# A change to a kernel

A Trainium2 kernel in Tile for eight cores. Each change is traced through the code before it is run; then its result is given, and at the end why.

## The inputs

From the reference program:

~~~python
kernel_name = 'mk_metaformer_d1_conv_nhwc768_r4_41262d'
~~~

The reference program's inputs, by name, type and shape, before any split over the cores:

~~~text
x: bfloat16 [4, 32, 32, 192]
L0_conv_Wq: bfloat16 [192, 192]
L0_conv_bq: bfloat16 [192]
L0_conv_Wk: bfloat16 [192, 192]
L0_conv_bk: bfloat16 [192]
L0_conv_Wv: bfloat16 [192, 192]
L0_conv_bv: bfloat16 [192]
L0_conv_Wp: bfloat16 [192, 192]
L0_conv_bp: bfloat16 [192]
L0_conv_rel_h: bfloat16 [63, 16]
L0_conv_rel_w: bfloat16 [63, 16]
L0_ffn_w1: bfloat16 [768, 192]
L0_ffn_b1: bfloat16 [768]
L0_ffn_alpha_w1: bfloat16 [768]
L0_ffn_alpha_a1: bfloat16 [192]
L0_ffn_w2: bfloat16 [192, 768]
L0_ffn_b2: bfloat16 [192]
L0_ffn_alpha_w2: bfloat16 [192]
L0_ffn_alpha_a2: bfloat16 [768]
~~~

## The kernel

This version passes the check below.

~~~python
import concourse.bass as bass
from concourse import mybir
F32 = mybir.dt.float32
BF = mybir.dt.bfloat16
I8 = mybir.dt.int8
I32 = mybir.dt.int32
ACT = mybir.ActivationFunctionType
OP = mybir.AluOpType
AX = mybir.AxisListType
ET = mybir.EngineType
def input_shard_spec():
    return {"x": (("core_a", "core_b"), None, None, None)}
def win(ap, dims):
    return bass.AP(ap.tensor, ap.offset, [list(ap.ap[0])] + [list(d) for d in dims])
def kernel(tc, ins, outs):
    nc = tc.nc
    pe, dve, act, pool = nc.tensor, nc.vector, nc.scalar, nc.gpsimd
    from contextlib import ExitStack
    with ExitStack() as es:
        sb = es.enter_context(tc.tile_pool(name="sb", bufs=1))
        wk = es.enter_context(tc.tile_pool(name="wk", bufs=2))
        pp = es.enter_context(tc.tile_pool(name="pp", bufs=8))
        psM = es.enter_context(tc.tile_pool(name="psM", bufs=1, space=bass.MemoryType.PSUM))
        Mb = psM.tile([128, 512], F32, name="Mb")
        Ob = psM.tile([128, 512], F32, name="Ob")
        def M_view(rows, dt, *dims):
            n = 1
            for d in dims:
                n *= d
            v = Mb[0:rows, :] if dt == F32 else Mb[0:rows, :].bitcast(dt)
            names = "abc"[:len(dims)]
            return v[:, 0:n].rearrange(f"p ({' '.join(names)}) -> p {' '.join(names)}", **dict(zip(names, dims)))
        es.enter_context(tc.manual_schedule(engines={ET.PE, ET.Activation, ET.DVE}))
        xin = ins["x"].rearrange("b h w c -> (b h w) c")
        x = sb.tile([128, 8, 192], BF, name="x")
        xv = xin.rearrange("(p j) c -> p j c", j=8)
        nc.sync.dma_start(out=x[:, 0:4, :], in_=xv[:, 0:4, :])
        nc.scalar.dma_start(out=x[:, 4:8, :], in_=xv[:, 4:8, :])
        act.preload_act_table_set("natural_log_exp_and_others")
        def cload(name, shape, src, eng=nc.sync):
            t = sb.tile(shape, BF, name=name)
            eng.dma_start(out=t[:], in_=src)
            return t
        wq_s = cload("wq_s", [96, 2, 192], ins["L0_conv_Wq"].rearrange("(k p) n -> p k n", p=96))
        rel_s = sb.tile([63, 2, 16], BF, name="rel_s")
        nc.sync.dma_start(out=rel_s[:, 0, :], in_=ins["L0_conv_rel_w"][:, :])
        nc.sync.dma_start(out=rel_s[:, 1, :], in_=ins["L0_conv_rel_h"][:, :])
        wk_s = cload("wk_s", [96, 2, 192], ins["L0_conv_Wk"].rearrange("(k p) n -> p k n", p=96))
        ppid = nc.tensor.partition_id()
        phalf = pe.snap((ppid % 2) * 512)
        poff = pe.snap(16 - (ppid % 2) * 16)
        warm = sb.tile([128, 512], BF, name="warm")
        dve.memset(warm[:].bitcast(I32), 0)
        wqp = sb.tile([128, 2, 12, 32], BF, name="wqp")
        wkp = sb.tile([128, 2, 12, 32], BF, name="wkp")
        wv = sb.tile([128, 2, 192], BF, name="wv")
        dve.memset(wqp[:].bitcast(I32), 0)
        nc.sync.dma_start(out=wqp[112:113, 1, :, 0:16], in_=ins["L0_conv_bq"].rearrange("(o h c) -> o h c", o=1, c=16))
        dve.memset(wv[96:128, 1, :].bitcast(I32), 0)
        nc.sync.dma_start(out=wv[0:96], in_=ins["L0_conv_Wv"].rearrange("(k p) n -> p k n", p=96))
        nc.sync.dma_start(out=wv[112:113, 1, :], in_=ins["L0_conv_bv"][None, :])
        io = sb.tile([128, 128], I32, name="io")
        pool.iota(io[:], [[1, 128]], base=128, channel_multiplier=-1)
        ioj = sb.tile([63, 63], I32, name="ioj")
        pool.iota(ioj[:], [[1, 63]], base=0, channel_multiplier=1)
        pool.memset(wkp[:].bitcast(I32), 0)
        rhw = sb.tile([63, 2, 4, 128], BF, name="rhw")
        pool.memset(rhw[:].bitcast(I32), 0)
        xnT = sb.tile([128, 2, 1024], BF, name="xnT")
        ident = sb.tile([128, 128], BF, name="ident")
        dve.tensor_single_scalar(ident[:], io[:], 128.0, OP.is_equal)
        j62 = sb.tile([63, 63], BF, name="j62")
        dve.tensor_single_scalar(j62[:], ioj[:], 62.0, OP.is_equal)
        io2 = sb.tile([128, 128], I32, name="io2")
        dve.tensor_single_scalar(io2[:], io[:], 31, OP.bitwise_and)
        i32t = sb.tile([128, 128], BF, name="i32t")
        dve.tensor_single_scalar(i32t[:], io2[:], 0.0, OP.is_equal)
        wbh = sb.tile([128, 32, 4, 32], BF, name="wbh")
        idv = ident[:].rearrange("p (h c) -> p h c", c=32)[:, :, 0:16].unsqueeze(1).to_broadcast([128, 16, 4, 16])
        dve.tensor_copy(wbh[:, 0:16, :, 0:16], idv)
        e112 = sb.tile([128, 1], F32, name="e112")
        dve.tensor_copy(e112[:], ident[:, 112:113])
        xc = xnT[96:128, 1, :].rearrange("p (r a w) -> p r a w", r=2, a=16)
        idk = ident[96:128, 96:112]
        eps6 = sb.tile([128, 1], F32, name="eps6")
        dve.memset(eps6[:], 1e-6)
        eps5 = sb.tile([128, 1], F32, name="eps5")
        dve.memset(eps5[:], 1e-5)
        spid = nc.sync.partition_id()
        shalf = spid % 2
        xo = sb.tile([128, 2, 2, 192], BF, name="xo")
        nc.sync.dma_start(out=xo[:], in_=xin[bass.ds(shalf * 512, 512), :].rearrange("(c p j) n -> p c j n", c=2, j=2))
        w1 = cload("w1", [128, 6, 192], ins["L0_ffn_w1"].rearrange("(p k) c -> p k c", k=6))
        w2 = cload("w2", [96, 2, 768], ins["L0_ffn_w2"].rearrange("(p k) n -> p k n", k=2))
        aw1 = cload("aw1", [128, 6], ins["L0_ffn_alpha_w1"].rearrange("(p k) -> p k", k=6))
        b1 = cload("b1", [128, 6], ins["L0_ffn_b1"].rearrange("(p k) -> p k", k=6))
        aw2 = cload("aw2", [96, 2], ins["L0_ffn_alpha_w2"].rearrange("(p k) -> p k", k=2))
        def bload(name, n):
            return cload(name, [128, n], ins[name][None, :].to_broadcast([128, n]))
        wp = sb.tile([128, 3, 192], BF, name="wp")
        pool.memset(wp[:].bitcast(I32), 0)
        for h in range(4):
            nc.sync.dma_start(out=wp[32 * h:32 * h + 16, :, :],
                              in_=ins["L0_conv_Wp"].rearrange("(g h c) n -> h c g n", h=4, c=16)[h])
        bp = bload("L0_conv_bp", 192)
        b2 = bload("L0_ffn_b2", 192)
        aw2b = bload("L0_ffn_alpha_w2", 192)
        aa1 = bload("L0_ffn_alpha_a1", 192)
        aa2 = bload("L0_ffn_alpha_a2", 768)
        psP = tc.tile_pool(name="psP", bufs=1, space=bass.MemoryType.PSUM)
        pP = psP.__enter__()
        def P_tile(i, shape=(128, 512), dt=F32):
            return pP.tile(list(shape), dt, name=f"P{i}", tag=f"P{i}")
        def warmup(n, w=512):
            for i in range(n):
                pe.matmul(Ob[:, 0:w], lhsT=warm[:, 0:128], rhs=warm[:, 0:w], start=True, stop=True)
        warmup(10)
        for h in range(4):
            pool.tensor_copy(rhw[:, :, h, 32 * h:32 * h + 16], rel_s[:])
        pool.tensor_copy(wqp[0:96, :, :, 0:16], wq_s[:].rearrange("p k (h c) -> p k h c", c=16))
        pool.tensor_copy(wkp[0:96, :, :, 0:16], wk_s[:].rearrange("p k (h c) -> p k h c", c=16))
        pool.tensor_scalar(wkp[96:128, 1, :, 16:32], idk.unsqueeze(1).to_broadcast([32, 12, 16]), 4.0, None, OP.mult)
        pool.tensor_copy(wbh[:, 16:32, :, 0:16], idv)
        trw = sb.tile([128, 4, 64], BF, name="trw")
        trh = sb.tile([128, 4, 48], BF, name="trh")
        wbw = sb.tile([128, 32, 128], BF, name="wbw")
        def rel_tables():
            tt = P_tile(4)
            tw = tt[:, 0:256].rearrange("p (h a) -> p h a", a=64)
            th = tt[:, 256:448].rearrange("p (h a) -> p h a", a=48)
            for h in range(4):
                pe.matmul(tw[:, h, 0:63], lhsT=rhw[:, 0, h, :], rhs=j62[:], start=True, stop=True)
            for h in range(4):
                pe.matmul(th[:, h, 0:47], lhsT=rhw[:, 1, h, :], rhs=j62[:, bass.ds(poff, 47)], start=True, stop=True)
            act.copy(trh[:, :, 0:47], th[:, :, 0:47])
            act.copy(trw[:, :, 0:63], tw[:, :, 0:63])
            for h in range(4):
                pool.tensor_copy(wbh[:, :, h, 16:32], win(trh[:, h, 0:1], [[1, 32], [1, 16]]))
        def rel_windows(h):
            dve.tensor_copy(wbw[:, :, 32 * h:32 * h + 32], win(trw[:, h, 0:1], [[1, 32], [1, 32]]))
        def ln_tiles(n, name):
            return (sb.tile([128, n, 6], F32, name="st" + name), sb.tile([128, n, 2], F32, name="mv" + name),
                    sb.tile([128, 3, n], F32, name="rn" + name))
        def ln_stats(L, src, js):
            for j in js:
                dve.bn_stats(L[0][:, j, :], src(j))
            for j in js:
                dve.bn_aggr(L[1][:, j, :], L[0][:, j:j + 1, :])
        def ln_rstd(L, eps):
            act.activation(L[2][:, 0], L[1][:, :, 1], ACT.Ln, bias=eps[:])
            act.activation(L[2][:, 1], L[2][:, 0], ACT.Exp, scale=-0.5)
        def ln_shift(L, extra=None):
            rs, nb = L[2][:, 1], L[2][:, 2]
            if extra is not None:
                dve.tensor_scalar(rs, rs, extra, None, OP.mult)
            dve.scalar_tensor_tensor(nb, L[1][:, :, 0], -1.0, rs, OP.mult, OP.mult)
            return rs, nb
        xn = sb.tile([128, 8, 192], BF, name="xn")
        xnTv = xnT[0:96].rearrange("c k (p j) -> c k j p", j=8)
        LA = [ln_tiles(4, f"a{q}") for q in range(2)]
        def norm_x(q, jj, eng):
            rs, nb = LA[q][2][:, 1], LA[q][2][:, 2]
            j = 4 * q + jj
            if eng is act:
                act.activation(xn[:, j, :], x[:, j, :], ACT.Identity, bias=nb[:, jj:jj + 1], scale=rs[:, jj:jj + 1])
            else:
                dve.tensor_scalar(xn[:, j, :], x[:, j, :], rs[:, jj:jj + 1], nb[:, jj:jj + 1], OP.mult, OP.add)
        def transpose_x(tp, q, jj):
            for k in range(2):
                pe.transpose(tp[k][:, jj, :], xn[:, 4 * q + jj, 96 * k:96 * k + 96], ident[:])
        ln_stats(LA[0], lambda j: x[:, j, :], range(4))
        dve.tensor_scalar(xc, idk.unsqueeze(1).unsqueeze(3).to_broadcast([32, 2, 16, 32]), e112[96:128, :], None, OP.add)
        ln_rstd(LA[0], eps6)
        rel_tables()
        ln_stats(LA[1], lambda j: x[:, 4 + j, :], range(2))
        ln_shift(LA[0])
        tp0 = [P_tile(i, (96, 4, 128), BF) for i in (0, 1)]
        tp1 = [P_tile(i, (96, 4, 128), BF) for i in (2, 3)]
        norm_x(0, 3, act)
        for jj in range(2):
            norm_x(0, jj, dve)
        ln_stats(LA[1], lambda j: x[:, 4 + j, :], range(2, 4))
        ln_rstd(LA[1], eps6)
        norm_x(0, 2, dve)
        ln_shift(LA[1])
        norm_x(1, 3, act)
        for jj in range(4):
            transpose_x(tp0, 0, jj)
            warmup(1)
        for jj in range(3):
            norm_x(1, jj, dve)
        act.copy(xnTv[:, 0, 0:4, :], tp0[0][:])
        rel_windows(0)
        for jj in range(4):
            transpose_x(tp1, 1, jj)
            warmup(1)
        dve.tensor_copy(xnTv[:, 1, 0:4, :], tp0[1][:])
        act.copy(xnTv[:, 0, 4:8, :], tp1[0][:])
        dve.tensor_copy(xnTv[:, 1, 4:8, :], tp1[1][:])
        rel_windows(1)
        rel_windows(2)
        KA = (96, 113)
        qg = sb.tile([128, 3, 512], BF, name="qg")
        kg = sb.tile([128, 3, 1024], BF, name="kg")
        vp = sb.tile([128, 8, 12, 32], BF, name="vp")
        qh = [sb.tile([128, 3, 512], BF, name=f"qh{i}") for i in range(2)]
        qw = sb.tile([128, 3, 512], BF, name="qw")
        pool.memset(vp[:, :, :, 16:32], 1.0)
        qga = qg[:].rearrange("p g (a w) -> p g a w", w=32)
        qwa = qw[:].rearrange("p g (a w) -> p g w a", w=32)
        def mm_q(ps, g):
            for k in range(2):
                pe.matmul(ps, lhsT=wqp[0:KA[k], k, 4 * g:4 * g + 4, :],
                          rhs=xnT[0:KA[k], k, bass.ds(phalf, 512)], start=k == 0, stop=k == 1)
        def mm_k(ps, g, i):
            for k in range(2):
                pe.matmul(ps, lhsT=wkp[0:KA[k], k, 4 * g:4 * g + 4, :], rhs=xnT[0:KA[k], k, 512 * i:512 * i + 512],
                          start=k == 0, stop=k == 1)
        def mm_h(ps, g, i):
            v = ps[:, :].rearrange("p (a w) -> p a w", w=32)
            for a in range(16):
                pe.matmul(v[:, a, :], lhsT=wbh[:, 16 * i + 15 - a, :, :], rhs=qga[:, g, a, :], start=True, stop=True)
        def mm_w(ps, g):
            v = ps[:, :].rearrange("p (w a) -> p w a", a=16)
            for w in range(32):
                pe.matmul(v[:, w, :], lhsT=wbw[:, 31 - w, :], rhs=qga[:, g, :, w], start=True, stop=True)
        def mm_v(ps, b):
            for i in range(2):
                for k in range(2):
                    pe.matmul(ps[:, 192 * i:192 * i + 192], lhsT=xnT[0:KA[k], k, 128 * (b + i):128 * (b + i) + 128],
                              rhs=wv[0:KA[k], k, :], start=k == 0, stop=k == 1)
        def out_w(g, ps):
            dve.tensor_copy(qwa[:, g], ps[:, :].rearrange("p (w a) -> p w a", a=16))
        def out_v(b, ps):
            dve.tensor_copy(vp[:, b:b + 2, :, 0:16], ps[:, 0:384].rearrange("p (b h c) -> p b h c", b=2, c=16))
        q0, k0, k1, h0, h1, w0 = (P_tile(i) for i in range(6))
        mm_q(q0[:], 0)
        mm_k(k0[:], 0, 0)
        dve.tensor_copy(qg[:, 0], q0[:])
        act.mul(kg[:, 0, 0:512], k0[:], 0.25)
        mm_v(Mb, 0)
        mm_v(Ob, 2)
        mm_h(h0[:], 0, 0)
        rel_windows(3)
        mm_w(w0[:], 0)
        act.copy(qh[0][:, 0], h0[:])
        out_w(0, w0[:])
        mm_k(k1[:], 0, 1)
        mm_h(h1[:], 0, 1)
        act.mul(kg[:, 0, 512:1024], k1[:], 0.25)
        out_v(0, Mb)
        out_v(2, Ob)
        dve.tensor_copy(qh[1][:, 0], h1[:])
        psP.__exit__(None, None, None)
        psS = es.enter_context(tc.tile_pool(name="psS", bufs=2, space=bass.MemoryType.PSUM, reuse_waits="tile"))
        def S_tile(shape=(128, 3, 512), dt=F32):
            return psS.tile(list(shape), dt, name="S", tag="S")
        def job_q(g):
            mm_q(Mb[:, :], g)
            dve.tensor_copy(qg[:, g], Mb[:, :])
        def job_k(g, i):
            mm_k(Mb[:, :], g, i)
            dve.tensor_scalar(kg[:, g, 512 * i:512 * i + 512], Mb[:, :], 0.25, None, OP.mult)
        def job_h(g, i):
            mm_h(Mb, g, i)
            dve.tensor_copy(qh[i][:, g], Mb[:, :])
        def job_w(g):
            mm_w(Mb, g)
            out_w(g, Mb)
        def job_v(b):
            mm_v(Mb, b)
            out_v(b, Mb)
        W = {}
        def prep_scalars():
            a1 = sb.tile([128, 4], F32, name="a1")
            dve.tensor_reduce(a1[:, 0:1], aa1[:], AX.X, OP.add)
            dve.tensor_reduce(a1[:, 1:2], aa2[:], AX.X, OP.add)
            dve.tensor_scalar(a1[:, 0:1], a1[:, 0:1], 1.0 / 192, None, OP.mult)
            dve.tensor_scalar(a1[:, 1:2], a1[:, 1:2], 1.0 / 768, None, OP.mult)
            dve.reciprocal(a1[:, 2:4], a1[:, 0:2])
            a1m, a2m, W["ia1"], W["ia2"] = (a1[:, i:i + 1] for i in range(4))
            W["s1"] = sb.tile([128, 6], F32, name="s1")
            dve.tensor_scalar(W["s1"][:], aw1[:], a1m, None, OP.mult)
            W["b1"] = sb.tile([128, 6], F32, name="b1f")
            dve.tensor_copy(W["b1"][:], b1[:])
            W["gam"] = sb.tile([128, 192], F32, name="gam")
            dve.tensor_scalar(W["gam"][:], aw2b[:], a2m, None, OP.mult)
            lim = sb.tile([128, 4], F32, name="lim")
            dve.tensor_scalar(lim[:, 0:1], W["ia2"], 10.0, None, OP.mult)
            dve.tensor_scalar(lim[:, 1:2], W["ia2"], -10.0, None, OP.mult)
            dve.tensor_tensor(lim[:, 2:3], lim[:, 0:1], lim[:, 1:2], OP.max)
            dve.tensor_tensor(lim[:, 3:4], lim[:, 0:1], lim[:, 1:2], OP.min)
            dve.tensor_scalar(lim[:, 0:1], lim[:, 2:3], 7.0, None, OP.min)
            W["hi"] = lim[:, 0:1]
            lo8 = sb.tile([128, 1], I8, name="lo8")
            dve.tensor_scalar(lo8[:], lim[:, 3:4], -8.0, None, OP.max)
            dve.tensor_copy(lim[:, 1:2], lo8[:])
            W["lo"] = lim[:, 1:2]
            W["iaw1"] = sb.tile([128, 6], F32, name="iaw1")
            dve.reciprocal(W["iaw1"][:], aw1[:])
            W["iaw2"] = sb.tile([96, 2], F32, name="iaw2")
            dve.reciprocal(W["iaw2"][:], aw2[:])
            W["xr"] = sb.tile([128, 2, 2, 192], F32, name="xr")
            pool.tensor_tensor(W["xr"][:], xo[:], bp[:].unsqueeze(1).unsqueeze(1).to_broadcast([128, 2, 2, 192]), OP.add)
        w18 = sb.tile([128, 6, 192], I8, name="w18")
        wq1 = sb.tile([128, 6, 192], BF, name="wq1")
        w28 = sb.tile([96, 2, 768], I8, name="w28")
        wq2 = sb.tile([96, 2, 768], BF, name="wq2")
        wq1T = sb.tile([96, 2, 6, 128], BF, name="wq1T")
        wq2T = sb.tile([128, 6, 192], BF, name="wq2T")
        wq2v = wq2[:].rearrange("p c (h k) -> p c k h", k=6)
        wq2Tv = wq2T[:].rearrange("p k (d c) -> p c k d", c=2)
        def prep_w1(i):
            for k in (3 * i, 3 * i + 1, 3 * i + 2):
                dve.tensor_scalar(w18[:, k], w1[:, k], W["iaw1"][:, k:k + 1], None, OP.mult)
            dve.tensor_scalar(wq1[:, 3 * i:3 * i + 3], w18[:, 3 * i:3 * i + 3], 7.0, -8.0, OP.min, OP.max)
        def prep_w2(c):
            dve.tensor_scalar(w28[:, c], w2[:, c], W["iaw2"][:, c:c + 1], None, OP.mult)
            dve.tensor_scalar(wq2[:, c], w28[:, c], 7.0, -8.0, OP.min, OP.max)
        def job_w1t(c):
            m = M_view(96, BF, 6, 128)
            for k in range(6):
                pe.transpose(m[:, k, :], wq1[:, k, 96 * c:96 * c + 96], ident[:])
            dve.tensor_copy(wq1T[:, c], m)
        def job_w2t(c):
            m = M_view(128, BF, 6, 96)
            for k in range(6):
                pe.transpose(m[:, k, :], wq2v[:, c, k, :], ident[0:96, 0:96])
            dve.tensor_copy(wq2Tv[:, c], m)
        on = sb.tile([128, 3, 512], BF, name="on")
        onv = on[:].rearrange("p g (c t j) -> p g c j t", c=2, j=2)
        t_ = sb.tile([128, 2, 2, 192], F32, name="t_")
        tb = sb.tile([128, 2, 2, 192], F32, name="tb")
        xq8 = sb.tile([128, 2, 2, 192], I8, name="xq8")
        xq = sb.tile([128, 2, 2, 192], BF, name="xq")
        xqT = sb.tile([96, 2, 2, 256], BF, name="xqT")
        hq = sb.tile([128, 2, 6, 256], BF, name="hq")
        yo = sb.tile([128, 2, 2, 192], BF, name="yo")
        yf = sb.tile([128, 2, 2, 192], F32, name="yf")
        LB = [ln_tiles(2, f"b{c}") for c in range(2)]
        def tail_proj(c):
            m = M_view(128, F32, 2, 192)
            for j in range(2):
                for g in range(3):
                    pe.matmul(m[:, j], lhsT=onv[:, g, c, j, :], rhs=wp[:, g, :], start=g == 0, stop=g == 2)
            for j in range(2):
                dve.tensor_tensor(t_[:, c, j], m[:, j], W["xr"][:, c, j], OP.add)
            pool.tensor_tensor(tb[:, c], t_[:, c], b2[:].unsqueeze(1).to_broadcast([128, 2, 192]), OP.add)
            ln_stats(LB[c], lambda j: t_[:, c, j, :], range(2))
        def tail_rstd(c):
            ln_rstd(LB[c], eps5)
        def tail_quant(c):
            rs, nb = ln_shift(LB[c], W["ia1"])
            for j in range(2):
                dve.tensor_scalar(xq8[:, c, j], t_[:, c, j], rs[:, j:j + 1], nb[:, j:j + 1], OP.mult, OP.add)
                dve.tensor_scalar(xq[:, c, j], xq8[:, c, j], 7.0, -8.0, OP.min, OP.max)
        def tail_xqT(c):
            m = M_view(96, BF, 2, 2, 128)
            for j in range(2):
                for k in range(2):
                    pe.transpose(m[:, k, j, :], xq[:, c, j, 96 * k:96 * k + 96], ident[:])
            dve.tensor_copy(xqT[:, c].rearrange("p k (j t) -> p k j t", j=2), m)
        def tail_ffn1(c):
            s = S_tile([128, 6, 256])
            for k in range(6):
                for i in range(2):
                    pe.matmul(s[:, k, :], lhsT=wq1T[:, i, k, :], rhs=xqT[:, c, i], start=i == 0, stop=i == 1)
            act.preload_act_table_set("gelu_and_others")
            for k in range(6):
                gl = wk.tile([128, 256], F32, name="gl")
                act.activation(gl[:], s[:, k, :], ACT.Gelu, bias=W["b1"][:, k:k + 1], scale=W["s1"][:, k:k + 1])
                g8 = wk.tile([128, 256], I8, name="g8")
                dve.tensor_scalar(g8[:], gl[:], W["ia2"], W["hi"], OP.mult, OP.min)
                dve.tensor_scalar(hq[:, c, k], g8[:], W["lo"], None, OP.max)
            if c == 0:
                act.preload_act_table_set("natural_log_exp_and_others")
        def tail_ffn2(c):
            m = M_view(128, F32, 2, 192)
            for k in range(6):
                for j in range(2):
                    pe.matmul(m[:, j], lhsT=hq[:, c, k, 128 * j:128 * j + 128], rhs=wq2T[:, k, :],
                              start=k == 0 and j == 0, stop=k == 5 and j == 1)
            for j in range(2):
                dve.tensor_tensor(yf[:, c, j], m[:, j], W["gam"][:], OP.mult)
                dve.tensor_tensor(yo[:, c, j], yf[:, c, j], tb[:, c, j], OP.add)
        every = [sb.tile([128, 8, 384], BF, name=f"every{c}") for c in range(2)]
        ov = outs[0].rearrange("b h w c -> (b h w c)").rearrange("(r c p f) -> c p r f", r=8, c=2, p=128)
        def tail_gather(c):
            with tc.collective(replica_groups=[list(range(8))], shared_outs=[every[c][:]], sems=1) as cc:
                (recv,) = cc.sems
                cc.remote_dma_broadcast_einops(every[c][:], yo[:, c].rearrange("p j c -> p (j c)"), remote_sem=recv,
                                               repeat="R p f -> S p R f")
                cc.wait_inc(recv, 16, acquire=[every[c][:]])
            if c == 0:
                nc.sync.dma_start(out=ov[c], in_=every[c][:])
            else:
                nc.sync.dma_start(out=ov[c, :, 0:4], in_=every[c][:, 0:4])
                nc.scalar.dma_start(out=ov[c, :, 4:8], in_=every[c][:, 4:8])
        seq = [(c, g, b2_, h) for c in range(2) for g in range(3) for b2_ in range(4) for h in range(4)]
        tiles = [seq[3 * i:3 * i + 3] for i in range(32)]
        quads = [(c, g, b2_) for c in range(2) for g in range(3) for b2_ in range(4)]
        P = {}
        def scores(t):
            s = S_tile()
            def each():
                for sub in range(2):
                    for i, (c, g, bb, h) in enumerate(tiles[t]):
                        yield (s[:, i, 256 * sub:256 * sub + 256], slice(32 * h, 32 * h + 32), g, 2 * bb + sub,
                               slice(256 * c, 256 * c + 256), sub)
            for o, r, g, b, q, sub in each():
                pe.matmul(o, lhsT=kg[r, g, 128 * b:128 * b + 128], rhs=qh[b // 4][r, g, q], start=sub == 0, stop=False)
            for o, r, g, b, q, sub in each():
                pe.matmul(o, lhsT=i32t[r, :], rhs=qw[r, g, q], start=False, stop=sub == 1)
            p = pp.tile([128, 3, 512], BF, name="P", tag="P")
            act.activation(p[:], s[:], ACT.Exp)
            for i, job in enumerate(tiles[t]):
                P[job] = p[:, i, :]
        def av(quad):
            c, g, bb = quad
            for sub in range(2):
                for h in range(4):
                    pe.matmul(Ob[32 * h:32 * h + 32, 0:256], lhsT=vp[:, 2 * bb + sub, 4 * g + h, :],
                              rhs=P[c, g, bb, h][:, 256 * sub:256 * sub + 256],
                              start=bb == 0 and sub == 0, stop=bb == 3 and sub == 1)
            if bb == 3:
                normalise(c, g)
        def normalise(c, g):
            l = wk.tile([128, 256], F32, name="l")
            r = wk.tile([128, 256], F32, name="r")
            o = on[:, g, 256 * c:256 * c + 256]
            if (c, g) != (1, 2):
                ob = wk.tile([128, 256], F32, name="ob")
                dve.tensor_copy(ob[:], Ob[:, 0:256])
                dve.stream_shuffle(l[:], ob[:], [16] * 32)
                dve.reciprocal(r[:], l[:])
                dve.tensor_tensor(o, ob[:], r[:], OP.mult)
            else:
                dve.stream_shuffle(l[:], Ob[:, 0:256], [16] * 32)
                act.activation(r[:], l[:], ACT.Ln)
                act.activation(r[:], r[:], ACT.Exp, scale=-1.0)
                dve.tensor_tensor(o, Ob[:, 0:256], r[:], OP.mult)
        plan = {
            0: [(job_q, 1)], 1: [(job_v, 4)], 2: [(job_k, 1, 0)], 3: [(job_w, 1)], 4: [(job_h, 1, 0)],
            5: [(job_k, 1, 1)], 6: [(job_v, 6), (job_q, 2)], 7: [(job_h, 1, 1)], 8: [(job_k, 2, 0), (job_w, 2)],
            9: [(job_h, 2, 0)], 10: [(prep_scalars,)],
            11: [(job_k, 2, 1), (prep_w1, 0)], 12: [(job_h, 2, 1), (prep_w1, 1)],
            14: [(job_w1t, 0), (prep_w2, 0)], 16: [(job_w1t, 1), (prep_w2, 1)],
            18: [(job_w2t, 0)], 20: [(job_w2t, 1)],
            21: [(tail_proj, 0)], 23: [(tail_rstd, 0), (tail_quant, 0)], 25: [(tail_xqT, 0)], 26: [(tail_ffn1, 0)],
            30: [(tail_ffn2, 0), (tail_gather, 0)],
        }
        nq = 0
        for t in range(32):
            scores(t)
            if t % 2 == 1:
                while nq < 24 and 4 * nq + 3 < 3 * (t - 1):
                    av(quads[nq])
                    nq += 1
                    if nq % 4 == 0:
                        break
            for f, *a in plan.get(t, ()):
                f(*a)
        while nq < 24:
            av(quads[nq])
            nq += 1
        tail_proj(1)
        tail_rstd(1)
        tail_quant(1)
        tail_xqT(1)
        tail_ffn1(1)
        tail_ffn2(1)
        tail_gather(1)
~~~

## The check

Each version is built for the chip and then run in the instruction-level simulator with its race detector on. The run must end, and the outputs must be finite and agree with the reference within bounds. A version can fail by a data race, a semaphore race, a deadlock, NaN or inf, wrong values, a read of memory that it has not written, or a refusal by the build. The simulator fills memory that was never written with NaN and refuses most reads of bytes that still belong to an earlier tile. Tile gives a tile its slot at its first write; tiles of one tag take their slots in the order in which the code first writes them, while other ready work may be reordered; a deadlock over slots is found when the kernel is built. The race detector takes semaphore waits and drains, with what follows from them, as order. Queue order serves between TensorE's matmuls and transposes, except in the row-tile case below; on another engine it does not order a compute instruction's write after an earlier compute instruction's read, whatever the distance. It also counts as data races, when nothing orders them, two engines on one PSUM bank and 32-partition quadrant, reads included; two matmuls from different row tiles of one tiling mode into one bank and quadrant; and two Pool instructions in which different Q7 cores both read or both write the same 16 partitions, the cores being counted from each operand's start partition. A wait on an engine's compute instruction covers its earlier compute instructions. Most reads of SBUF or PSUM bytes last written under another tensor's name are refused, padding included.

## Change 1, to the kernel above

~~~diff
--- before.py
+++ after.py
@@ -114,9 +114,14 @@
         def warmup(n, w=512):
             for i in range(n):
                 pe.matmul(Ob[:, 0:w], lhsT=warm[:, 0:128], rhs=warm[:, 0:w], start=True, stop=True)
+        def warmup2(n):
+            d = P_tile(4)
+            for i in range(n):
+                pe.matmul(d[:], lhsT=warm[:, 0:128], rhs=warm[:], start=True, stop=True)
         warmup(10)
         for h in range(4):
             pool.tensor_copy(rhw[:, :, h, 32 * h:32 * h + 16], rel_s[:])
+        pool.tensor_scalar(xc, idk.unsqueeze(1).unsqueeze(3).to_broadcast([32, 2, 16, 32]), e112[96:128, :], None, OP.add)
         pool.tensor_copy(wqp[0:96, :, :, 0:16], wq_s[:].rearrange("p k (h c) -> p k h c", c=16))
         pool.tensor_copy(wkp[0:96, :, :, 0:16], wk_s[:].rearrange("p k (h c) -> p k h c", c=16))
         pool.tensor_scalar(wkp[96:128, 1, :, 16:32], idk.unsqueeze(1).to_broadcast([32, 12, 16]), 4.0, None, OP.mult)
@@ -169,7 +174,6 @@
             for k in range(2):
                 pe.transpose(tp[k][:, jj, :], xn[:, 4 * q + jj, 96 * k:96 * k + 96], ident[:])
         ln_stats(LA[0], lambda j: x[:, j, :], range(4))
-        dve.tensor_scalar(xc, idk.unsqueeze(1).unsqueeze(3).to_broadcast([32, 2, 16, 32]), e112[96:128, :], None, OP.add)
         ln_rstd(LA[0], eps6)
         rel_tables()
         ln_stats(LA[1], lambda j: x[:, 4 + j, :], range(2))
@@ -184,21 +188,21 @@
         norm_x(0, 2, dve)
         ln_shift(LA[1])
         norm_x(1, 3, act)
+        warmup(2)
         for jj in range(4):
             transpose_x(tp0, 0, jj)
-            warmup(1)
+        warmup(2)
         for jj in range(3):
             norm_x(1, jj, dve)
         act.copy(xnTv[:, 0, 0:4, :], tp0[0][:])
-        rel_windows(0)
         for jj in range(4):
             transpose_x(tp1, 1, jj)
-            warmup(1)
+        warmup(4)
         dve.tensor_copy(xnTv[:, 1, 0:4, :], tp0[1][:])
         act.copy(xnTv[:, 0, 4:8, :], tp1[0][:])
         dve.tensor_copy(xnTv[:, 1, 4:8, :], tp1[1][:])
+        rel_windows(0)
         rel_windows(1)
-        rel_windows(2)
         KA = (96, 113)
         qg = sb.tile([128, 3, 512], BF, name="qg")
         kg = sb.tile([128, 3, 1024], BF, name="kg")
@@ -233,24 +237,24 @@
             dve.tensor_copy(qwa[:, g], ps[:, :].rearrange("p (w a) -> p w a", a=16))
         def out_v(b, ps):
             dve.tensor_copy(vp[:, b:b + 2, :, 0:16], ps[:, 0:384].rearrange("p (b h c) -> p b h c", b=2, c=16))
-        q0, k0, k1, h0, h1, w0 = (P_tile(i) for i in range(6))
+        q0, k0, k1, h0, w0 = (P_tile(i) for i in (0, 1, 2, 3, 5))
         mm_q(q0[:], 0)
+        dve.tensor_copy(qg[:, 0], q0[:])
         mm_k(k0[:], 0, 0)
-        dve.tensor_copy(qg[:, 0], q0[:])
         act.mul(kg[:, 0, 0:512], k0[:], 0.25)
+        rel_windows(2)
+        rel_windows(3)
         mm_v(Mb, 0)
+        mm_h(h0[:], 0, 0)
+        act.copy(qh[0][:, 0], h0[:])
+        mm_w(w0[:], 0)
+        out_w(0, w0[:])
         mm_v(Ob, 2)
-        mm_h(h0[:], 0, 0)
-        rel_windows(3)
-        mm_w(w0[:], 0)
-        act.copy(qh[0][:, 0], h0[:])
-        out_w(0, w0[:])
         mm_k(k1[:], 0, 1)
-        mm_h(h1[:], 0, 1)
         act.mul(kg[:, 0, 512:1024], k1[:], 0.25)
+        warmup2(2)
         out_v(0, Mb)
         out_v(2, Ob)
-        dve.tensor_copy(qh[1][:, 0], h1[:])
         psP.__exit__(None, None, None)
         psS = es.enter_context(tc.tile_pool(name="psS", bufs=2, space=bass.MemoryType.PSUM, reuse_waits="tile"))
         def S_tile(shape=(128, 3, 512), dt=F32):
@@ -271,6 +275,7 @@
             mm_v(Mb, b)
             out_v(b, Mb)
         W = {}
+        lazy = []
         def prep_scalars():
             a1 = sb.tile([128, 4], F32, name="a1")
             dve.tensor_reduce(a1[:, 0:1], aa1[:], AX.X, OP.add)
@@ -312,17 +317,23 @@
         wq2Tv = wq2T[:].rearrange("p k (d c) -> p c k d", c=2)
         def prep_w1(i):
             for k in (3 * i, 3 * i + 1, 3 * i + 2):
-                dve.tensor_scalar(w18[:, k], w1[:, k], W["iaw1"][:, k:k + 1], None, OP.mult)
-            dve.tensor_scalar(wq1[:, 3 * i:3 * i + 3], w18[:, 3 * i:3 * i + 3], 7.0, -8.0, OP.min, OP.max)
+                lazy.append(lambda k=k: dve.tensor_scalar(w18[:, k], w1[:, k], W["iaw1"][:, k:k + 1], None, OP.mult))
+            js = slice(3 * i, 3 * i + 3)
+            lazy.append(lambda: dve.tensor_scalar(wq1[:, js], w18[:, js], 7.0, -8.0, OP.min, OP.max))
         def prep_w2(c):
-            dve.tensor_scalar(w28[:, c], w2[:, c], W["iaw2"][:, c:c + 1], None, OP.mult)
-            dve.tensor_scalar(wq2[:, c], w28[:, c], 7.0, -8.0, OP.min, OP.max)
+            lazy.append(lambda: dve.tensor_scalar(w28[:, c], w2[:, c], W["iaw2"][:, c:c + 1], None, OP.mult))
+            lazy.append(lambda: dve.tensor_scalar(wq2[:, c], w28[:, c], 7.0, -8.0, OP.min, OP.max))
+        def flush():
+            while lazy:
+                lazy.pop(0)()
         def job_w1t(c):
+            flush()
             m = M_view(96, BF, 6, 128)
             for k in range(6):
                 pe.transpose(m[:, k, :], wq1[:, k, 96 * c:96 * c + 96], ident[:])
             dve.tensor_copy(wq1T[:, c], m)
         def job_w2t(c):
+            flush()
             m = M_view(128, BF, 6, 96)
             for k in range(6):
                 pe.transpose(m[:, k, :], wq2v[:, c, k, :], ident[0:96, 0:96])
@@ -339,6 +350,7 @@
         yf = sb.tile([128, 2, 2, 192], F32, name="yf")
         LB = [ln_tiles(2, f"b{c}") for c in range(2)]
         def tail_proj(c):
+            flush()
             m = M_view(128, F32, 2, 192)
             for j in range(2):
                 for g in range(3):
@@ -407,6 +419,8 @@
                     for i, (c, g, bb, h) in enumerate(tiles[t]):
                         yield (s[:, i, 256 * sub:256 * sub + 256], slice(32 * h, 32 * h + 32), g, 2 * bb + sub,
                                slice(256 * c, 256 * c + 256), sub)
+            if fill.get(t, 0):
+                pe.matmul(s[:, 0, 0:fill[t]], lhsT=warm[:, 0:128], rhs=warm[:, 0:fill[t]], start=True, stop=True)
             for o, r, g, b, q, sub in each():
                 pe.matmul(o, lhsT=kg[r, g, 128 * b:128 * b + 128], rhs=qh[b // 4][r, g, q], start=sub == 0, stop=False)
             for o, r, g, b, q, sub in each():
@@ -431,16 +445,17 @@
             if (c, g) != (1, 2):
                 ob = wk.tile([128, 256], F32, name="ob")
                 dve.tensor_copy(ob[:], Ob[:, 0:256])
-                dve.stream_shuffle(l[:], ob[:], [16] * 32)
-                dve.reciprocal(r[:], l[:])
-                dve.tensor_tensor(o, ob[:], r[:], OP.mult)
+                lazy.append(lambda: dve.stream_shuffle(l[:], ob[:], [16] * 32))
+                for i in range(0, 256, 64):
+                    lazy.append(lambda i=i: dve.reciprocal(r[:, i:i + 64], l[:, i:i + 64]))
+                lazy.append(lambda: dve.tensor_tensor(o, ob[:], r[:], OP.mult))
             else:
                 dve.stream_shuffle(l[:], Ob[:, 0:256], [16] * 32)
                 act.activation(r[:], l[:], ACT.Ln)
                 act.activation(r[:], r[:], ACT.Exp, scale=-1.0)
                 dve.tensor_tensor(o, Ob[:, 0:256], r[:], OP.mult)
         plan = {
-            0: [(job_q, 1)], 1: [(job_v, 4)], 2: [(job_k, 1, 0)], 3: [(job_w, 1)], 4: [(job_h, 1, 0)],
+            0: [(job_h, 0, 1)], 1: [(job_q, 1)], 2: [(job_k, 1, 0), (job_v, 4)], 3: [(job_w, 1)], 4: [(job_h, 1, 0)],
             5: [(job_k, 1, 1)], 6: [(job_v, 6), (job_q, 2)], 7: [(job_h, 1, 1)], 8: [(job_k, 2, 0), (job_w, 2)],
             9: [(job_h, 2, 0)], 10: [(prep_scalars,)],
             11: [(job_k, 2, 1), (prep_w1, 0)], 12: [(job_h, 2, 1), (prep_w1, 1)],
@@ -449,6 +464,7 @@
             21: [(tail_proj, 0)], 23: [(tail_rstd, 0), (tail_quant, 0)], 25: [(tail_xqT, 0)], 26: [(tail_ffn1, 0)],
             30: [(tail_ffn2, 0), (tail_gather, 0)],
         }
+        fill = {t: 256 for t in range(32)}
         nq = 0
         for t in range(32):
             scores(t)
@@ -460,6 +476,10 @@
                         break
             for f, *a in plan.get(t, ()):
                 f(*a)
+            for _ in range(2):
+                if lazy:
+                    lazy.pop(0)()
+        flush()
         while nq < 24:
             av(quads[nq])
             nq += 1
~~~

### Trace

1. The hunks, in order.
 - A: adds `warmup2(n)`, writing a new tile `d` of tag `P4`.
 - B: adds a Pool `tensor_scalar` into `xc` and removes the DVE one.
 - C: regroups `warmup` calls (PE writes to `Ob`); moves `rel_windows(0)` and drops `rel_windows(2)` here.
 - D: P tiles become tags 0, 1, 2, 3, 5 (no `h1`). The g=0 work is reordered, `rel_windows(2)` and `(3)` follow the `k0` evacuation, `warmup2(2)` is added, and the `qh[1]` write is removed.
 - E: adds the `lazy` list. `prep_w1`, `prep_w2` and most of `normalise` become deferred DVE operations, with `flush()` in `job_w1t`, `job_w2t`, `tail_proj` and after the loop.
 - F: adds a zero matmul into `s[:, 0, 0:256]` at the head of each `scores`.
 - G: the plan starts with `job_h,0,1`; `job_q 1` goes to t=1 and `job_v 4` to t=2. Two pops are added per trip.

2. Hunk A. `d = P_tile(4)` follows `tt` on tag `P4` (bufs=1). `tt` is read by `act.copy(trh...)` and `act.copy(trw...)`, both issued long before, so `d` gets the slot once those finish. Its matmuls write [128, 512] F32, one bank, from `warm`, which DVE memset in full (128×512 bf16 seen as I32). Nothing reads `d`. After `psP.__exit__`, psS takes over the six banks with `reuse_waits="tile"`, and the last accessor of `d` is PE, the same engine that first writes an S tile. PSUM: Mb, Ob and six P banks make 8, and later 2 + 2×3 = 8.

3. Hunk B, operands. Output `xnT[96:128, 1, :]` viewed [32, 2, 16, 32] in SBUF; input `idk` broadcast to the same shape; scalar `e112[96:128, :]`, F32 [32, 1]. No PSUM operand, which Pool could not access. Writers: `ident` and `e112` come from DVE earlier in the code, and Tile places those waits. Reader: `mm_q`, `mm_k`, `mm_v` take `xnT[0:113, 1]`, a tracked read after write from Pool to PE. The value is the same expression. The other writers of `xnT` (`xnTv`) touch partitions 0 to 95 only, so the removed DVE operation leaves no order behind that another access needed.

4. Hunk B, Q7 cores. Could a core mismatch race? From start partition 96, cores 0 and 1 serve 96..127. No other Pool instruction writes `xnT`. `wkp[96:128]` also starts at 96 and reads `idk` with the same cores. The later `wbh` copy reads `ident` from partition 0, so core 6 reads 96..111, including columns 96:112. That is a read beside a read with no data change. The same pairing stands between the unchanged `wkp[96:128]` operation and that copy, so the hunk adds one more member to a pair that already exists. No line printed orders the two; a small risk remains.

5. Hunk C. `warmup` only writes `Ob` on PE from zeros. The next real writer is `mm_v(Ob, 2)`, on the same queue, full-height matmuls, with `start=True` at k=0. Each `mm_v` group of 192 columns closes before the next starts. `rel_windows(0..3)` all precede `mm_w(w0[:], 0)` in code, so all 128 columns of `wbw` are written before it.

6. Hunk D, reads. Does every reader still follow its writer? `mm_h(h0)` reads `qga[:, 0]`, written by the copy of `q0` moved up. `mm_w` reads the same. `scores(0)` takes tiles[0] = (0,0,0,h=0..2): `kg[:, 0, 0:256]`, `qh[0][:, 0]`, `qw[:, 0]`, all written. `k1` on P2 follows `tp1[0]`, read by ACT; `h0` on P3 follows `tp1[1]`, read by DVE. Both were read earlier in their engine's order, so no slot cycle forms.

7. Hunk G. `qh[1][:, 0]` is first read when b//4 = 1, so bb=2: seq index 8, tile t=2. `job_h(0, 1)` runs at the end of t=0 through `Mb`, after `out_v(0, Mb)` has read it: in time. `qg[:, 1]` (t=1) feeds `job_w(1)` at t=3 and `job_h(1, 0)` at t=4. g=1 scores start at index 16, t=5; `job_k(1, 0)` ran at t=2. `vp` blocks 4 and 5 come from `job_v(4)` at t=2. `av` runs quad 0 at t=3 (3<6), then quads 1 and 2 at t=5 (7, 11<12). Quad 3 needs blocks 6, 7 from t=6 and runs at t=7 (15<18). All are in time.

8. Hunk E, closures. Do late bindings catch a wrong value? `k=k` and `i=i` are bound; `js`, `c`, `l`, `r`, `ob`, `o` are locals of one call. `W["iaw1"]` is set at t=10, before any prep push. The `reciprocal` slices cover 0, 64, 128, 192 to 256: all of `r` is written before the final multiply.

9. Hunk E, the run. t=7: normalise(0,0) pushes 6; pops at 7, 8, 9 empty it. t=11: 4 pushed, 2 left. t=12: 6, then 4 left. t=13: normalise(0,1) pushes 6, 10, then 8 left. t=14: `job_w1t(0)` flushes, so both halves of `wq1` exist before the transposes. `prep_w2(0)` and `(1)` empty at t=14 and 16. t=17: normalise(0,2) (47<48), flushed at t=18. `tail_proj(0)` at 21 finds all of `on` for c=0. normalise(1,0) comes at t=23, (1,1) at t=29 (79<84), emptied at 31. At t=31 quads up to 21 run (87<90); `flush()`; then 22 and 23, where (1,2) writes `l`, `r` directly with `lazy` empty.

10. Hunk E, slots. Tags `l`, `r`, `ob` have bufs=2 and at most one normalisation is pending, so first writes keep call order and no slot is awaited by its own holder. `Ob` is still copied out at once, so the next quad's `start=True` waits on that copy, not on deferred work.

11. Hunk F. Does the filler spoil accumulation or collide? `s[:, 0]` is one bank (512 F32). The filler is the S tile's first write, so it carries the wait on the earlier Exp. The next write there, at sub=0, has `start=True`, which clears the whole bank's bits in the written quadrants and overwrites (the Trainium skill, PSUM page). sub=1 then finds clear bits in 256:512 and overwrites; `i32t` matmuls add. The value is unaffected.

12. Hunk F, row tiles. The filler has K=128, the full array; scores have K=32 at rows 32h. These are not two row tiles of one tiling mode, and the filler's rows include each score's rows, so queue order holds: MATMULs start and complete in program order (the Trainium skill, TensorE page). Within bank i only one h occurs, so no two 32-row tiles share a bank. `fill` is assigned before the first call of `scores`.

13. Weighing. No dependency is lost. The riskiest new access is the full-height filler into the bank that 32-row matmuls then write; `start=sub == 0` closes its value, and the difference of tiling mode closes its order. The second is the Pool write of `xc`, with tracked producers and readers. The forecast is a pass.

Verdict before the run: it passes the check (chance of passing: 85 in 100).

### Result

The version passed the check.

## Why change 1 passed

A near version produced NaN or inf:

~~~text
concourse.bass_interp.WorkerFailure: Worker process crashed during simulation: 1 (exit code 1), 2 (exit code 1), 3 (exit code 1), 4 (exit code 1), 5 (exit code 1), 6 (exit code 1), 7 (exit code 1), 8 (exit code 1)
Worker 1 raised bass_rust.NonfiniteError: Mb_106 has 36864 nan elements, 50%
(The other workers' errors are in this exception's `raised`, and on stderr.)
~~~

From that version to this one:

~~~diff
--- before.py
+++ after.py
@@ -324,5 +324,9 @@
             lazy.append(lambda: dve.tensor_scalar(w28[:, c], w2[:, c], W["iaw2"][:, c:c + 1], None, OP.mult))
             lazy.append(lambda: dve.tensor_scalar(wq2[:, c], w28[:, c], 7.0, -8.0, OP.min, OP.max))
+        def flush():
+            while lazy:
+                lazy.pop(0)()
         def job_w1t(c):
+            flush()
             m = M_view(96, BF, 6, 128)
             for k in range(6):
@@ -330,4 +334,5 @@
             dve.tensor_copy(wq1T[:, c], m)
         def job_w2t(c):
+            flush()
             m = M_view(128, BF, 6, 96)
             for k in range(6):
@@ -346,4 +351,5 @@
         LB = [ln_tiles(2, f"b{c}") for c in range(2)]
         def tail_proj(c):
+            flush()
             m = M_view(128, F32, 2, 192)
             for j in range(2):
@@ -474,6 +480,5 @@
                 if lazy:
                     lazy.pop(0)()
-        while lazy:
-            lazy.pop(0)()
+        flush()
         while nq < 24:
             av(quads[nq])
~~~

The easiest place to break is the deferral of DVE work into `lazy`. `job_w1t`, `job_w2t` and `tail_proj` read `wq1`, `wq2` and `on`, whose writers may still be queued when the reader's code runs, and from the data Tile makes a read wait only for a writer already issued in code. `flush()` at the head of those three functions issues the queue first.

The near version lacks those calls. By the code, `prep_w1(0)` queues 4 at t=11 and `prep_w1(1)` 4 at t=12, while two are popped a trip. At the end of t=13 the operations for k=5 and the clip writing `wq1[:, 3:6]` are still queued, ahead of six from normalise(0,1). So `job_w1t(0)` at t=14 transposes blocks 3 to 5 before anything has written them. The simulator fills unwritten memory with NaN. The view `M_view(96, BF, 6, 128)` holds 96×768 = 73728 elements, and three of six blocks are 36864, the message's "36864 nan elements, 50%".

Counting on without flushes (not run), `job_w2t(0)` at t=18 would find `prep_w2(0)` still queued, and `tail_proj(0)` at t=21 would find four of normalise(0,2)'s six operations queued. With the flush in `job_w1t` alone, though, the queue is empty after t=14 and t=16, and normalise(0,2)'s six are popped by t=19, so by this count every writer that `job_w2t` and `tail_proj` need is already issued; the other two calls are a safeguard in this plan.

The trace in hindsight. Step 9 decided it: it counted 8 operations left after t=13 and closed the read with the flush in `job_w1t`, and the near version's 50% matches the half of `wq1` that this leaves unwritten. Step 10's slot order, step 11's filler and step 7's plan order stand with the pass. Step 4 left a doubt, that no printed line orders the Pool write of `xc`, which reads `ident` with core 0, and the later `wbh` copy, which reads the same partitions with core 6. The detector reported no race on this build, which settles nothing about the chip.

To carry over. When writes are moved into a queue drained a few per trip, count the entries left at each reader's trip, and check that a flush precedes every reader whose writers may still be queued.
